# A change to a kernel

A Trainium2 kernel in raw Bass. Each change is traced through the code before it is run; then its result is given, and at the end why.

## The inputs

From the reference program:

~~~python
kernel_name = 'mk_prb_d2_jaxref_r4_0341c4'
~~~

The reference program's inputs, by name, type and shape:

~~~text
L0_attn_hidden_states: float32 [1, 4096, 256]
L0_attn_c_attn_w: float32 [256, 768]
L0_attn_c_attn_b: float32 [768]
L0_attn_c_proj_w: float32 [256, 256]
L0_attn_c_proj_b: float32 [256]
L0_ffn_kernel: bfloat16 [256, 256]
L0_ffn_input_scale: float32 [1]
L0_ffn_kernel_scale: float32 [1]
L0_ffn_bias: bfloat16 [256]
L1_attn_Wqkv: float32 [256, 768]
L1_attn_Wproj: float32 [256, 256]
L1_ffn_n1_w: float32 [256]
L1_ffn_n2_w: float32 [256]
L1_ffn_wq: float32 [256, 256]
L1_ffn_wk: float32 [256, 256]
L1_ffn_wv: float32 [256, 256]
L1_ffn_wo: float32 [256, 256]
L1_ffn_qn_w: float32 [16]
L1_ffn_kn_w: float32 [16]
L1_ffn_gate_w: float32 [4, 256]
L1_ffn_e0_up: float32 [512, 256]
L1_ffn_e0_down: float32 [256, 512]
L1_ffn_e1_w1: float32 [512, 256]
L1_ffn_e1_w2: float32 [512, 256]
L1_ffn_e1_down: float32 [256, 512]
L1_ffn_e2_l1: float32 [512, 256]
L1_ffn_e2_l2: float32 [512, 512]
L1_ffn_e2_l3: float32 [512, 512]
L1_ffn_e2_l4: float32 [256, 512]
L1_ffn_e3_down: float32 [256, 256]
L1_ffn_e3_up: float32 [512, 256]
L1_ffn_e3_out: float32 [256, 512]
~~~

## The kernel

This version passes the check below. Parts that the changes do not touch are left out, as marked.

~~~python
from contextlib import ExitStack
import numpy as np
import concourse.bass as bass
from concourse import mybir
F32 = mybir.dt.float32
BF16 = mybir.dt.bfloat16
F16 = mybir.dt.float16
U32 = mybir.dt.uint32
F32R = mybir.dt.float32r
ALU = mybir.AluOpType
ACT = mybir.ActivationFunctionType
AX = mybir.AxisListType
P = 128
TOKENS, DIM = 4096, 256
HEADS, HEAD_DIM = 16, 16
STRIP = 512
STRIPS = TOKENS // STRIP
BLOCKS = STRIP // P
DC = DIM // P
GROUP = 4
GROUPS = HEADS // GROUP
GCOL = 32
# ... lines 23 to 33 left out
LN_EPS = 1e-5
# ... lines 35 to 37 left out
QK = 2 * DIM
# ... lines 39 to 44 left out
        self.engine, self.sem, self.n = engine, sem, 0
    def then(self, instruction):
        instruction.then_inc(self.sem, 1)
        self.n += 1
    def settle(self):
        self.engine.wait_ge(self.sem, self.n)
def rows_of(dram, strip):
    return dram[strip * STRIP:(strip + 1) * STRIP, :].rearrange("(b p) n -> p b n", p=P)
# ... lines 53 to 55 left out
def products(pe, out_ap, left, right, chunks):
    pairs = [(l, r, c) for c in range(chunks) for l, r in ((0, 0), (0, 1), (1, 0))]
    for n, (l, r, c) in enumerate(pairs):
        m = pe.matmul(out_ap, left(l, c), right(r, c), start=(n == 0), stop=(n == len(pairs) - 1))
    return m
def _build(nc, ctx, d, out):
    pe, dve, act, pool, sp = nc.tensor, nc.vector, nc.scalar, nc.gpsimd, nc.sync
    def sem(name):
        return ctx.enter_context(nc.semaphore(name))
    def sbuf(stack, name, shape, dt=F32):
        return stack.enter_context(nc.sbuf_tensor(name, shape, dt))
    def scratch(name, shape, dt=F32):
        return nc.dram_tensor(name, shape, dt).ap()
    base_d = scratch("base_scratch", (TOKENS, DIM))
    x1_d = scratch("x1_scratch", (TOKENS, DIM))
    xn_d = scratch("xn_scratch", (TOKENS, DIM))
    parts_d = [[scratch(f"parts_scratch{a}_{s}", (QK, TOKENS)) for s in range(2)] for a in range(3)]
# ... lines 73 to 76 left out
    psum = ctx.enter_context(nc.psum_tensor("psum", [P, 8, 512], F32))
    ident = sbuf(ctx, "ident", [P, P])
    tri_query = sbuf(ctx, "tri_query", [P, P], BF16)
    consts_in = sem("consts_in")
    chain, pool_chain = Chain(dve, sem("dve_chain")), Chain(pool, sem("pool_chain"))
    w = {}
    def matrix(stack, name, src, n_in, n_out, first=0):
        shape = [P, n_in // P, n_out - first]
        high, low = sbuf(stack, name + "_high", shape, F32R), sbuf(stack, name + "_low", shape, F32R)
        w[name] = (high, low)
        view = src[:, first:n_out].rearrange("(c p) n -> p c n", p=P)
        return [(view[:, c, :], high[:, c, :], low[:, c, :]) for c in range(n_in // P)]
    def stage_end(finals):
        for engine in (pe, dve, act, pool, sp):
            for last_sem, value in finals:
                engine.wait_ge(last_sem, value)
    def newton(ve, rs, t):
        chain.then(dve.tensor_tensor(t, rs, rs, ALU.mult))
        chain.settle()
        chain.then(dve.tensor_tensor(t, t, ve, ALU.mult))
        chain.settle()
        chain.then(dve.tensor_scalar(t, t, -0.5, 1.5, ALU.mult, ALU.add))
        chain.settle()
        return dve.tensor_tensor(rs, rs, t, ALU.mult)
# ... lines 101 to 103 left out
    mask_k2 = sbuf(sparse_early, "mask_k2", [P, 2, 2 * P * STRIDE - STRIP], F16)
    eye2_h = sbuf(sparse_early, "eye2_h", [P, 2, P], F16)
    tri0_q2 = sbuf(sparse_early, "tri0_q2", [P, 2, P], F16)
    tri0_k2 = sbuf(sparse_early, "tri0_k2", [P, 2, P], F16)
    sparse_halves = ((eye2_h, "c_ident_h"), (mask_k2, "c_mask_k"), (tri0_q2, "c_tri0_q"), (tri0_k2, "c_tri0_k"))
    sparse_masks_in = sem("masks_sparse_in")
    SPARSE_MASKS = 16 * (1 + 2 * len(sparse_halves))
    def load_halves(tile, name, loaded):
        for odd in range(2):
# ... lines 113 to 126 stand in the diff
        qk_done, qk_copied, v_done, v_biased = sem("qk0_done"), sem("qk0_copied"), sem("v0_done"), sem("v0_biased")
        parts_turned, part_high_set, part_low_set = sem("parts0_turned"), sem("part0_high_set"), sem("part0_low_set")
        ones_filled, ones_stored = sem("ones_filled"), sem("ones_stored")
        strided_set, strided_stored = sem("strided_set"), sem("strided_stored")
        gemm8_done, y_copied, summed = sem("gemm8_done"), sem("y_copied"), sem("base_summed")
        stage = [sbuf(st1, f"stage1_{i}", [P, 3 * DIM]) for i in range(DC)]
        bqkv = sbuf(st1, "bqkv0", [P, 3 * DIM])
        bqk_t = sbuf(st1, "bqk_t", [P, QK // P])
        bproj = sbuf(st1, "bproj0", [P, DIM])
# ... lines 136 to 142 stand in the diff
        q8_b = sbuf(st1, "q8_b", [P, DC, STRIP])
        q8_c = sbuf(st1, "q8_c", [P, DC, STRIP])
        q8_x = sbuf(st1, "q8_x", [P, DC, STRIP], BF16)
        xns = [sbuf(st1, f"xn_s{i}", [P, BLOCKS, DIM]) for i in range(2)]
        xt = [(sbuf(st1, f"xt_high{i}", [P, DC, STRIP], F32R), sbuf(st1, f"xt_low{i}", [P, DC, STRIP], F32R)) for i in range(2)]
        xqs = [sbuf(st1, f"xq_s{i}", [P, DC, STRIP], BF16) for i in range(2)]
        qkns = [sbuf(st1, f"qkn_s{i}", [P, BLOCKS, QK]) for i in range(2)]
        ves = [sbuf(st1, f"ve_s{i}", [P, BLOCKS, HEADS * GCOL]) for i in range(2)]
# ... lines 151 to 168 stand in the diff
                              (kraw[:], d["L0_ffn_kernel"].rearrange("(c p) n -> p c n", p=P)),
                              (bias8[:], d["L0_ffn_bias"].partition_broadcast(P)),
                              (scales[:, 0:1], d["L0_ffn_input_scale"].partition_broadcast(P)),
                              (scales[:, 1:2], d["L0_ffn_kernel_scale"].partition_broadcast(P))):
                sp.dma_start(tile, src).then_inc(weights_in, 16)
# ... lines 174 to 213 stand in the diff
            for s in range(STRIPS):
                high_low = xt[s % 2]
                pe.wait_ge(xt_split, s + 1)
                for b in range(BLOCKS):
                    tok = slice(b * P, (b + 1) * P)
                    i = BLOCKS * s + b
                    if i >= 2:
                        pe.wait_ge(qk_copied, i - 1)
                    products(pe, psum[:, 4 + i % 2, :], lambda l, c: high_low[l][:, c, tok],
                             lambda r, c: wqkv[r][:, c, 0:QK], DC).then_inc(qk_done, 1)
                    half = b // 2
                    if b % 2 == 0 and s >= 1:
                        pe.wait_ge(y_copied, 2 * (s - 1) + half + 1)
                    m = products(pe, psum[:, 6 + half, b % 2 * DIM:(b % 2 + 1) * DIM], lambda l, c: high_low[l][:, c, tok],
# ... lines 228 to 247 stand in the diff
                    for b in (2 * half, 2 * half + 1):
                        for c in range(DC):
# ... lines 250 to 255 stand in the diff
                act.activation(small[:, 1, :], small[:, 0, :], ACT.Sqrt).then_inc(rooted, 1)
            def high(s):
                act.wait_ge(turned, s + 1)
# ... lines 259 to 265 stand in the diff
                    act.wait_ge(quantised, n)
                act.activation(q8_c[:, :, 0:width], q8_a[:, :, 0:width], ACT.Square).then_inc(squared, 1)
            def square_nans(n, width):
                act.wait_ge(marked, n + 1)
# ... lines 270 to 320 stand in the diff
                chain.then(newton(ve, rs, t))
                chain.settle()
                if s >= 2:
                    dve.wait_ge(turned, s - 1)
                for b in range(BLOCKS):
                    m = dve.tensor_scalar(xn[:, b, :], x[:, b, :], mv[:, b, 0:1], rs[:, b:b + 1], ALU.subtract, ALU.mult)
                    if b < BLOCKS - 1:
                        chain.then(m)
# ... lines 329 to 339 stand in the diff
                chain.settle()
                chain.then(dve.tensor_tensor(a, a, b, ALU.add))
                chain.settle()
                dve.tensor_tensor(a, a, b, ALU.subtract).then_inc(rounded, 1)
            def find_nans(n, width):
                c = q8_c[:, :, 0:width]
                dve.wait_ge(squared, n + 1)
                dve.tensor_scalar(c, c, FP8_FIRST_NAN ** 2, 3e38, ALU.is_ge, ALU.mult).then_inc(marked, 1)
            def write(n, width, out_tile):
                dve.wait_ge(rounded, n + 1)
# ... lines 350 to 362 stand in the diff
                dve.wait_ge(stage_in[c], 16)
                chain.then(dve.tensor_copy(wqkv[0][:, c, :], stage[c][:]))
                chain.settle()
                dve.tensor_tensor(wqkv[1][:, c, :], stage[c][:], wqkv[0][:, c, :].bitcast(F32), ALU.subtract).then_inc(wqkv_split, 1)
            dve.wait_ge(weights_in, 7 * 16)
# ... lines 368 to 380 stand in the diff
                        dve.wait_ge(v_stored[s % 2], 64 * (s // 2))
                    for i in range(2):
                        b = 2 * half + i
                        dve.tensor_tensor(
# ... lines 385 to 435 stand in the diff
            for s in range(STRIPS):
                if s + 1 < STRIPS:
                    base(s + 1)
                take_strided(s)
        embed_sp()
        embed_pe()
# ... lines 442 to 451 stand in the diff
        sparse = jobs == (0,)
        held = 4 if sparse else 8
        loads = 16 * (13 if sparse else 6)
        per_unit = loads + 32
        earlier = 0 if sparse else 4 * (16 * 13 + 32)
        groups = [(a, g) for a in jobs for g in range(GROUPS)]
        units = [(a, g, j if n % 2 == 0 else STRIPS - 1 - j) for n, (a, g) in enumerate(groups) for j in range(STRIPS)]
        sizes = [NSTR // P + 1 if sparse else BLOCKS * (j + 1) for _, _, j in units]
# ... lines 460 to 475 left out
        at = 0
        def emit_tiles(goal):
            nonlocal at
            while at < min(goal, len(ahead)):
                n, tile = ahead[at]
                first_tile = at == 0 or ahead[at - 1][0] != n
# ... lines 482 to 484 left out
                of_unit = at - 4 * (ends[n] - sizes[n])
                if of_unit == 5 and n >= 1:
                    order.append(("hand", n - 1, None))
                at += 1
                if at == 4 * ends[n]:
# ... lines 490 to 513 left out
        with ExitStack() as st:
# ... lines 515 to 556 left out
            def load_keys(queue, group, tokens, loaded):
                a, g = groups[group]
                for odd in range(2):
                    for i, (_, part) in enumerate(TERMS):
                        src = parts_d[a][part][DIM + g * GROUP * HEAD_DIM:DIM + (g + 1) * GROUP * HEAD_DIM, tokens]
                        first_row = odd * HALF + i * HEAD_DIM
                        queue.dma_start(keys[group % 2][first_row:first_row + HEAD_DIM, :, tokens].bitcast(F32),
                                        src.rearrange("(h o e) t -> o e h t", o=2, e=HEAD_DIM)[odd]).then_inc(loaded, 16)
# ... lines 565 to 567 left out
            def load_strided(g):
                for odd in range(2):
                    for i, (_, part) in enumerate(TERMS):
                        src = str_d[part][g * GROUP * HEAD_DIM:(g + 1) * GROUP * HEAD_DIM, :]
                        first_row = odd * HALF + i * HEAD_DIM
                        sp.dma_start(str_keys[g][first_row:first_row + HEAD_DIM, :, :].bitcast(F32),
                                     src.rearrange("(h o e) t -> o e h t", o=2, e=HEAD_DIM)[odd]).then_inc(str_in[g], 16)
                sp.dma_start(str_values[g][:], v_d[0][g].rearrange("(c p e) n -> p c e n", p=P, e=STRIDE)
                             [:, :, STRIDE - 1, :]).then_inc(str_in[g], 16)
            def attend_sp():
                def load_queries(n):
# ... lines 579 to 581 left out
                    for odd in range(2):
                        for i, (part, _) in enumerate(TERMS):
                            src = parts_d[a][part][g * GROUP * HEAD_DIM:(g + 1) * GROUP * HEAD_DIM, j * STRIP:(j + 1) * STRIP]
                            first_row = odd * HALF + i * HEAD_DIM
                            sp.dma_start(queries[n % held][first_row:first_row + HEAD_DIM, :, :].bitcast(F32),
                                         src.rearrange("(h o e) t -> o e h t", o=2, e=HEAD_DIM)[odd]).then_inc(queries_in[n % 8], 16)
                    if sparse:
                        for odd in range(2):
                            for i, (_, part) in enumerate(TERMS):
                                src = parts_d[a][part][DIM + g * GROUP * HEAD_DIM:DIM + (g + 1) * GROUP * HEAD_DIM, j * STRIP:(j + 1) * STRIP]
                                first_row = odd * HALF + i * HEAD_DIM
                                sp.dma_start(keys[n % held][first_row:first_row + HEAD_DIM, :, :].bitcast(F32),
                                             src.rearrange("(h o e) t -> o e h t", o=2, e=HEAD_DIM)[odd]).then_inc(queries_in[n % 8], 16)
                        sp.dma_start(values[n % held][:], v_d[a][g, j * STRIP:(j + 1) * STRIP, :].rearrange("(b p) n -> p b n", p=P)).then_inc(queries_in[n % 8], 16)
                def load_split(i):
                    tiles, loaded, chunks = splits
                    src, high, _ = chunks[i]
                    if i >= 2:
                        sp.wait_ge(split_done, i - 1)
                    sp.dma_start(tiles[i % 2][:, 0:high.shape[1]], src).then_inc(loaded[i % 2], 16)
# ... lines 602 to 615 left out
                for kind, n, what in order:
# ... lines 617 to 626 left out
                    elif kind == "out":
# ... lines 628 to 630 left out
                        sp.dma_start(rows_of(ao_d[a], j)[:, :, cols], aos[n % 2][:]).then_inc(ao_stored[n % 2], 16)
# ... lines 632 to 639 left out
            def attend_pe():
                def rows(h, n):
                    return slice(h % 2 * HALF, h % 2 * HALF + n)
                def add_masks(banks, mask, start, stop):
                    for part in range(2):
                        for odd, bank in banks:
                            own = slice(odd * HALF, (odd + 1) * HALF)
                            addend = mask[own, part, :]
                            if bank.shape[1] > addend.shape[1]:
                                addend = addend.unsqueeze(1).broadcast_to([HALF, BLOCKS, P])
                            m = pe.matmul(bank, eye2[own, part, :], addend, start=start and part == 0, stop=stop and part == 1)
# ... lines 651 to 655 left out
                for kind, n, what in order:
# ... lines 657 to 661 left out
                    if kind in ("tile", "hand", "out"):
                        e = side_at[kind, n, what]
                        bank = psum[:, 5 + e % 3, :]
                        if e >= 3:
                            pe.wait_ge(side_freed, e - 2)
                    if kind == "tile":
# ... lines 668 to 684 left out
                        else:
                            width = (b + 1) * P if kc == j else STRIP
                            m = pe.matmul(bank[:, 0:width], q[rows(h, TROWS), h // 2, b * P:(b + 1) * P],
                                          k[rows(h, TROWS), h // 2, kc * STRIP:kc * STRIP + width], start=True, stop=True)
                        m.then_inc(side_filled, 1)
                    elif kind == "hand":
                        pe.wait_ge(negated, past + n + 1)
                        pe.transpose(bank[0:MROWS * GROUP * BLOCKS, 0:P], neg_parts[n % 2][:].bitcast(F32).rearrange("p o s h b -> p (o s h b)"),
                                     ident[:]).then_inc(side_filled, 1)
                    elif kind == "out":
                        pe.wait_ge(pv_copied, past + n + 1)
                        for b in range(BLOCKS):
                            m = pe.transpose(bank[:, b * P:(b + 1) * P], outs[n % 2][:, b * P:(b + 1) * P], ident[:])
# ... lines 698 to 702 left out
                    elif kind == "score":
# ... lines 704 to 710 left out
                        pair = [psum[:, at2, :], psum[:, at2 + 1, :]]
                        if not sparse:
                            diagonal = c >= BLOCKS * j
                            first_col = max(0, c - BLOCKS * j) * P
                            for odd in range(2):
                                own, full = rows(odd, SROWS), pair[odd]
# ... lines 717 to 729 left out
                        else:
                            add_masks(list(enumerate(pair)), tri0_k2, True, False)
                            for b in range(BLOCKS):
                                at = b * P
# ... lines 734 to 760 left out
            def attend_act():
                if sparse:
                    act.wait_ge(bias_set, 1)
                for n, (a, g, j) in enumerate(units):
                    for c in range(sizes[n]):
# ... lines 766 to 769 left out
                        for half in range(2):
# ... lines 771 to 775 left out
                            act.activation(probs[i % 6][:, :, first_col:STRIP], psum[:, at2:at2 + 2, first_col:STRIP],
                                           ACT.Exp, scale=SCALE, **extra).then_inc(exp_done, 1)
# ... lines 778 to 780 left out
                    act.activation(outs[n % 2][:], psum[:, 4, :], ACT.Copy).then_inc(pv_copied, 1)
            def attend_dve():
# ... lines 783 to 793 left out
                for kind, n, what in order:
                    if kind == "tile":
# ... lines 796 to 800 left out
                        if kc in ("strided", j):
                            width, mask = STRIP, None
# ... lines 803 to 805 left out
                            else:
                                width = (b + 1) * P
# ... lines 808 to 819 left out
                    elif kind == "negate":
# ... lines 821 to 825 left out
                        high = n3[:, :, 0].rearrange("p o h b -> p h o b")
                        low = n3[:, :, 1].rearrange("p o h b -> p h o b")
# ... lines 828 to 832 left out
                        dve.tensor_tensor(low, negs, high.bitcast(F32), ALU.subtract).then_inc(negated, 1)
                    elif kind == "hand":
# ... lines 835 to 838 left out
                        dve.tensor_copy(neg_rows[n % 2][:], psum[0:MROWS * GROUP * BLOCKS, 5 + e % 3, 0:P]).then_inc(side_freed, 1)
                    elif kind == "out":
# ... lines 841 to 843 left out
                        turned = bank.rearrange("p (b h n) -> p b h n", b=BLOCKS, n=GCOL)
# ... lines 845 to 848 left out
                        dve.tensor_tensor(aos[n % 2][:].rearrange("p b (h n) -> p b h n", h=GROUP), turned[:, :, :, 0:HEAD_DIM],
                                          r[:].unsqueeze(3).broadcast_to([P, BLOCKS, GROUP, HEAD_DIM]), ALU.mult).then_inc(side_freed, 1)
            def attend_pool():
                tiles, loaded, chunks = splits
                def load(group):
                    if group == 1:
                        pool.wait_ge(weighed, ends[0])
                    else:
                        pool.wait_ge(weighed, ends[STRIPS * (group - 1) - 1])
                    load_keys(pool, group, slice(0, TOKENS), keys_in[group % 2])
                    load_values(pool, group)
# ... lines 860 to 863 left out
                for i, (src, high, low) in enumerate(chunks):
                    part = tiles[i % 2][:, 0:high.shape[1]]
# ... lines 866 to 868 left out
                    pool.tensor_tensor(low, part, high.bitcast(F32), ALU.subtract).then_inc(split_done, 1)
# ... lines 870 to 883 left out
        chunk for name, src, n_out in (("wproj0", d["L0_attn_c_proj_w"], DIM), ("w_rotary", d["L1_attn_Wqkv"], 3 * DIM),
                                       ("w_moe_qkv", d["moe_qkv"], 3 * DIM))
        for chunk in matrix(middle_early, name, src, DIM, n_out)]), 0)
    with sparse_early, middle_early, ExitStack() as st3:
        weights_in = sem("middle_weights_in")
        base_in, ao_in = ([sem(f"{k}{i}") for i in range(2)] for k in ("base_in", "ao0_in"))
        x1_stored, xn_stored = ([sem(f"{k}{i}") for i in range(2)] for k in ("x1_stored", "xn1_stored"))
        v_stored = [sem(f"v{i}_stored") for i in (1, 2)]
        parts_stored = [sem(f"parts1_{i}_stored") for i in range(2)]
        ones_set = sem("v1_ones_set")
        ao_turned, ao_high_set, ao_split = sem("ao_turned"), sem("ao_high_set"), sem("ao_split")
        x1_done, x1_summed, var_ready, rooted, normed = (
# ... lines 896 to 898 left out
        head_copied, head_squared, head_summed, scaled, heads_ready = (
            sem("head_copied"), sem("head_squared"), sem("head_summed"), sem("heads_scaled"), sem("heads_ready"))
        v_done, v_copied = sem("v1_done"), sem("v1_copied")
        parts_turned, part_high_set, part_low_set = sem("parts1_turned"), sem("part1_high_set"), sem("part1_low_set")
# ... lines 903 to 906 left out
        xs = [sbuf(st3, f"base_in{i}", [P, BLOCKS, DIM]) for i in range(2)]
        aos = [sbuf(st3, f"ao_in{i}", [P, BLOCKS, DIM]) for i in range(2)]
        aot = (sbuf(st3, "aot_high", [P, DC, STRIP], F32R), sbuf(st3, "aot_low", [P, DC, STRIP], F32R))
        xns = [sbuf(st3, f"xn1_s{i}", [P, BLOCKS, DIM]) for i in range(2)]
        hs = sbuf(st3, "h_s", [P, BLOCKS, DIM])
        xts = [(sbuf(st3, f"xt1_high{i}", [P, DC, STRIP], F32R), sbuf(st3, f"xt1_low{i}", [P, DC, STRIP], F32R)) for i in range(2)]
        qkns = [sbuf(st3, f"qkn1_s{i}", [P, BLOCKS, QK]) for i in range(3)]
        ves = [sbuf(st3, f"ve1_s{i}", [P, BLOCKS, HEADS * GCOL]) for i in range(2)]
        st_, mv = sbuf(st3, "ln1_stats", [P, BLOCKS, 6]), sbuf(st3, "ln1_mv", [P, BLOCKS, 2])
# ... lines 916 to 923 left out
        parts = [tuple(sbuf(st3, f"part1_{i}_{k}", [P, QK // P, STRIP], F32R) for k in ("high", "low")) for i in range(2)]
# ... lines 925 to 939 left out
        def pair(kind, n, half):
            at = 2 * (pair_at[kind, n, half] % 2)
            return psum[:, at:at + 2, :]
# ... lines 943 to 950 left out
        def middle_sp():
            def load(s):
                if s >= 2:
                    sp.wait_ge(x1_stored[s % 2], 16 * (s // 2))
                    sp.wait_ge(normed, s - 1)
                sp.dma_start(xs[s % 2][:], rows_of(base_d, s)).then_inc(base_in[s % 2], 16)
                if s >= 2:
                    sp.wait_ge(ao_turned, s - 1)
                sp.dma_start(aos[s % 2][:], rows_of(ao_d[0], s)).then_inc(ao_in[s % 2], 16)
            def store_x(s):
                sp.wait_ge(x1_summed, 2 * (s + 1))
                sp.dma_start(rows_of(x1_d, s), xs[s % 2][:]).then_inc(x1_stored[s % 2], 16)
                sp.wait_ge(normed, s + 1)
                sp.dma_start(rows_of(xn_d, s), xns[s % 2][:]).then_inc(xn_stored[s % 2], 16)
            def store_v(s, a):
                sp.wait_ge(v_copied, 8 * s + 4 * a)
                for g in range(GROUPS):
                    dst = v_d[a][g, s * STRIP:(s + 1) * STRIP, :].rearrange("(b p) n -> p b n", p=P)
                    sp.dma_start(dst, ves[a - 1][:, :, g * GROUP * GCOL:(g + 1) * GROUP * GCOL]).then_inc(v_stored[a - 1], 16)
            def store_parts(s, a):
                k = parts_at[s, a]
                sp.wait_ge(part_low_set, 2 * (k + 1))
                for i in range(2):
                    dst = parts_d[a][i][:, s * STRIP:(s + 1) * STRIP].rearrange("(m p) t -> p m t", p=P)
                    sp.dma_start(dst, parts[k % 2][i][:].bitcast(F32)).then_inc(parts_stored[k % 2], 16)
            load(0)
            for tile, src in ((n1[:], d["L1_ffn_n1_w"].partition_broadcast(P)),
# ... lines 978 to 980 left out
                sp.dma_start(tile, src).then_inc(weights_in, 16)
# ... lines 982 to 994 left out
        def middle_pe():
            def wait_pair(kind, n, half):
                at = pair_at[kind, n, half]
                if at >= 2:
# ... lines 999 to 1003 left out
                    else:
                        pe.wait_ge(part_low_set, 2 * k + which + 1)
# ... lines 1006 to 1010 left out
            def turn_attention(s):
                wait_pair("ao", s, 0)
                pe.wait_ge(ao_in[s % 2], 16 * (s // 2 + 1))
                turn(aos[s % 2], pair("ao", s, 0)).then_inc(ao_turned, 1)
# ... lines 1015 to 1023 left out
            def turn_x(s):
                wait_pair("x", s, 0)
                pe.wait_ge(normed, s + 1)
                turn(xns[s % 2], pair("x", s, 0)).then_inc(x_turned, 1)
                wait_pair("x", s, 1)
                pe.wait_ge(h_ready, s + 1)
                turn(hs, pair("x", s, 1)).then_inc(x_turned, 1)
            def project(s, a, weight):
                xt = xts[a - 1]
                pe.wait_ge(x_split, 2 * s + a)
                for b in range(BLOCKS):
# ... lines 1035 to 1046 left out
                    products(pe, psum[:, 4 + b % 2, :], lambda l, c: xt[l][:, c, tok],
                             lambda r, c: weight[r][:, c, 0:QK], DC).then_inc(qk_done, 1)
# ... lines 1049 to 1092 left out
            def root(kind, s):
                at = root_at[kind, s]
                act.wait_ge(var_ready, at + 1)
                which = hsmall if kind == "heads" else small
                act.activation(which[:, 1, :], which[:, 0, :], ACT.Sqrt).then_inc(rooted, 1)
# ... lines 1098 to 1245 left out
                    dve.tensor_tensor(low_part[:, fs, :], pair("parts", k, half), high[:, fs, :].bitcast(F32), ALU.subtract).then_inc(part_low_set, 1)
# ... lines 1247 to 1319 left out
    for tile, src in ((wo[:], d["L1_ffn_wo"].rearrange("(c p) n -> p c n", p=P)[:, :, MASKED:DIM]),
                      (wp[:], d["L1_attn_Wproj"].rearrange("(c p) n -> p c n", p=P)),
                      (n2[:], d["L1_ffn_n2_w"].partition_broadcast(P)), (lower[:], d["c_lower"])):
# ... lines 1323 to 1333 left out
        var_ready, rooted, xf_ready, summed = sem("var2_ready"), sem("rooted2"), sem("xf_ready"), sem("end_summed")
# ... lines 1335 to 1352 left out
        turn_bank = psum[:, 0:2, :]
# ... lines 1354 to 1717 left out
    part = np.arange(P)[:, None]
# ... lines 1719 to 1764 left out
~~~

## The check

Each version is built for the chip and then run in the instruction-level simulator with its race detector on. The run must end, and the outputs must be finite and agree with the reference within bounds. A version can fail by a data race, a semaphore race, a deadlock, NaN or inf, wrong values, a read of memory that it has not written, or a refusal by the build. The simulator fills memory that was never written with NaN and refuses most reads of bytes that still belong to an earlier tile.

## Change 1, to the kernel above

~~~diff
--- before.py
+++ after.py
@@ -113,14 +113,15 @@
             sp.dma_start(tile[odd * HALF:(odd + 1) * HALF, :, :],
                          d[name][:, 0:tile.shape[2]].rearrange("(a r) n -> r a n", r=HALF)).then_inc(loaded, 16)
     with ExitStack() as st1:
-        weights_in, base_stored = sem("embed_weights_in"), [sem(f"base_stored{i}") for i in range(3)]
+        weights_in, base_stored = sem("embed_weights_in"), [sem(f"base_stored{i}") for i in range(4)]
         stage_in = [sem(f"wqkv_in{i}") for i in range(DC)]
-        x_in = [sem(f"x_in{i}") for i in range(3)]
+        x_in = [sem(f"x_in{i}") for i in range(4)]
         v_stored = [sem(f"v0_stored{i}") for i in range(2)]
-        parts_stored = sem("parts0_stored")
+        parts_stored = [sem(f"parts0_{i}_stored") for i in range(2)]
         ones_set, based = sem("v0_ones_set"), sem("based")
         var_ready, rooted, normed = sem("var0_ready"), sem("rooted0"), sem("normed0")
         turned, xt_high_set, xt_split = sem("xn_turned"), sem("xt_high_set"), sem("xt_split")
+        xt_rounded, scaled = sem("fp8_xt_rounded"), sem("fp8_scaled")
         wqkv_split = sem("wqkv_split")
         rounded, squared, marked, nan_squared, quantised = (
             sem("fp8_rounded"), sem("fp8_squared"), sem("fp8_marked"), sem("fp8_nan_squared"), sem("fp8_quantised"))
@@ -136,7 +137,7 @@
         kraw = sbuf(st1, "fp8_w_raw", [P, DC, DIM], BF16)
         bias8 = sbuf(st1, "fp8_bias", [P, DIM], BF16)
         scales = sbuf(st1, "fp8_scales", [P, 2])
-        xs = [sbuf(st1, f"x_in{i}", [P, BLOCKS, DIM]) for i in range(3)]
+        xs = [sbuf(st1, f"x_in{i}", [P, BLOCKS, DIM]) for i in range(4)]
         recip = sbuf(st1, "fp8_recip", [P, 2])
         product8 = sbuf(st1, "fp8_product", [P, 1])
         q8_a = sbuf(st1, "q8_a", [P, DC, STRIP])
@@ -151,18 +152,22 @@
         ys = [sbuf(st1, f"y_s{i}", [P, 2, DIM], BF16) for i in range(2)]
         st_, mv = sbuf(st1, "ln_stats", [P, BLOCKS, 6]), sbuf(st1, "ln_mv", [P, BLOCKS, 2])
         small = sbuf(st1, "ln_small", [P, 4, BLOCKS])
-        part_high, part_low = (sbuf(st1, f"part_0_{k}", [P, QK // P, STRIP], F32R) for k in ("high", "low"))
+        parts = [[sbuf(st1, f"part_0_{k}{i}", [P, QK // P, STRIP], F32R) for k in ("high", "low")] for i in range(2)]
         strided = sbuf(st1, "strided_parts", [P, 2, DC, STRIP // STRIDE])
         ones = sbuf(st1, "ones", [P, MROWS * PAIRS * TOKENS // P])
         wqkv = (sbuf(st1, "wqkv0_high", [P, DC, 3 * DIM], F32R), sbuf(st1, "wqkv0_low", [P, DC, 3 * DIM], F32R))
         kq = sbuf(st1, "fp8_w", [P, DC, DIM], BF16)
-        def pair(n):
-            at = 2 * (n % 2)
-            return psum[:, at:at + 2, :]
+        turn_bank = psum[:, 0:2, :]
+        def part_bank(f):
+            return psum[:, 2 + f % 2, :]
         def embed_sp():
+            def load(n):
+                if n >= 4:
+                    sp.wait_ge(base_stored[n % 4], 16 * (n // 4))
+                sp.dma_start(xs[n % 4][:], rows_of(d["L0_attn_hidden_states"], n)).then_inc(x_in[n % 4], 16)
             for tile, name in ((ident, "c_ident"), (tri_query, "c_tri_query")):
                 sp.dma_start(tile[:], d[name]).then_inc(consts_in, 16)
-            sp.dma_start(xs[0][:], rows_of(d["L0_attn_hidden_states"], 0)).then_inc(x_in[0], 16)
+            load(0)
             for tile, src in ((bqkv[:], d["L0_attn_c_attn_b"].partition_broadcast(P)),
                               (bqk_t[:], d["bias_by_feature"]),
                               (bproj[:], d["L0_attn_c_proj_b"].partition_broadcast(P)),
@@ -174,40 +179,48 @@
             w_view = d["L0_attn_c_attn_w"].rearrange("(c p) n -> p c n", p=P)
             for c in range(DC):
                 sp.dma_start(stage[c][:], w_view[:, c, :]).then_inc(stage_in[c], 16)
+            load(1)
             sp.dma_start(mask_q[:], d["c_mask_q"]).then_inc(sparse_masks_in, 16)
             for tile, name in sparse_halves:
                 load_halves(tile, name, sparse_masks_in)
             sp.wait_ge(ones_filled, 1)
             sp.dma_start(ones_d.rearrange("s g t -> (s g t)").rearrange("(p n) -> p n", p=P), ones[:]).then_inc(ones_stored, 16)
             for s in range(STRIPS):
-                if s + 1 < STRIPS:
-                    n = s + 1
-                    if n >= 3:
-                        sp.wait_ge(base_stored[n % 3], 16 * (n // 3))
-                    sp.dma_start(xs[n % 3][:], rows_of(d["L0_attn_hidden_states"], n)).then_inc(x_in[n % 3], 16)
+                if s + 2 < STRIPS:
+                    load(s + 2)
                 sp.wait_ge(v_biased, 4 * (s + 1))
                 for g in range(GROUPS):
                     dst = v_d[0][g, s * STRIP:(s + 1) * STRIP, :].rearrange("(b p) n -> p b n", p=P)
                     sp.dma_start(dst, ves[s % 2][:, :, g * GROUP * GCOL:(g + 1) * GROUP * GCOL]).then_inc(v_stored[s % 2], 16)
-                sp.wait_ge(part_low_set, 2 * (s + 1))
-                for i, part in enumerate((part_high, part_low)):
-                    dst = parts_d[0][i][:, s * STRIP:(s + 1) * STRIP].rearrange("(m p) t -> p m t", p=P)
-                    sp.dma_start(dst, part[:].bitcast(F32)).then_inc(parts_stored, 16)
+                for half in range(2):
+                    sp.wait_ge(part_low_set, 4 * s + 2 * half + 2)
+                    for i, part in enumerate(parts[s % 2]):
+                        dst = parts_d[0][i][half * DIM:(half + 1) * DIM, s * STRIP:(s + 1) * STRIP].rearrange("(m p) t -> p m t", p=P)
+                        sp.dma_start(dst, part[:, 2 * half:2 * half + 2, :].bitcast(F32)).then_inc(parts_stored[s % 2], 16)
                 sp.wait_ge(strided_set, 2 * (s + 1))
                 for i in range(2):
                     dst = str_d[i][:, s * (STRIP // STRIDE):(s + 1) * (STRIP // STRIDE)].rearrange("(m p) t -> p m t", p=P)
                     sp.dma_start(dst, strided[:, i, :, :]).then_inc(strided_stored, 16)
                 sp.wait_ge(summed, 2 * (s + 1))
-                sp.dma_start(rows_of(base_d, s), xs[s % 3][:]).then_inc(base_stored[s % 3], 16)
+                sp.dma_start(rows_of(base_d, s), xs[s % 4][:]).then_inc(base_stored[s % 4], 16)
         def embed_pe():
             def turn(s):
                 if s >= 1:
-                    pe.wait_ge(part_low_set, 2 * (s - 1) + 1)
+                    pe.wait_ge(xt_split, s)
+                    pe.wait_ge(xt_rounded, s)
                 pe.wait_ge(normed, s + 1)
                 for c in range(DC):
                     for b in range(BLOCKS):
-                        m = pe.transpose(pair(3 * s)[:, c, b * P:(b + 1) * P], xns[s % 2][:, b, c * P:(c + 1) * P], ident[:])
+                        m = pe.transpose(turn_bank[:, c, b * P:(b + 1) * P], xns[s % 2][:, b, c * P:(c + 1) * P], ident[:])
                 m.then_inc(turned, 1)
+            def turn_parts(s, half):
+                pe.wait_ge(qk_copied, BLOCKS * (s + 1))
+                for f in (2 * half, 2 * half + 1):
+                    if 4 * s + f >= 2:
+                        pe.wait_ge(part_low_set, 4 * s + f - 1)
+                    for b in range(BLOCKS):
+                        m = pe.transpose(part_bank(f)[:, b * P:(b + 1) * P], qkns[s % 2][:, b, f * P:(f + 1) * P], ident[:])
+                    m.then_inc(parts_turned, 1)
             pe.wait_ge(consts_in, 2 * 16)
             turn(0)
             pe.wait_ge(wqkv_split, DC)
@@ -228,20 +241,9 @@
                                  lambda r, c: wqkv[r][:, c, QK:QK + DIM], DC)
                     if b % 2 == 1:
                         m.then_inc(v_done, 1)
-                for half in range(2):
-                    n = 3 * s + 1 + half
-                    if half == 0 and s >= 1:
-                        pe.wait_ge(part_low_set, 2 * s)
-                    if half == 1:
-                        pe.wait_ge(xt_split, s + 1)
-                    pe.wait_ge(qk_copied, BLOCKS * (s + 1))
-                    for i in range(2):
-                        f = 2 * half + i
-                        for b in range(BLOCKS):
-                            m = pe.transpose(pair(n)[:, i, b * P:(b + 1) * P], qkns[s % 2][:, b, f * P:(f + 1) * P], ident[:])
-                    m.then_inc(parts_turned, 1)
                 if s + 1 < STRIPS:
                     turn(s + 1)
+                turn_parts(s, 0)
                 pe.wait_ge(quantised, s + 2)
                 for half in range(2):
                     pe.wait_ge(v_biased, 4 * s + 2 * half + 2)
@@ -250,6 +252,7 @@
                             m = pe.matmul(psum[:, 6 + half, b % 2 * DIM:(b % 2 + 1) * DIM], xqs[s % 2][:, c, b * P:(b + 1) * P],
                                           kq[:, c, :], start=(c == 0), stop=(c == DC - 1))
                     m.then_inc(gemm8_done, 1)
+                turn_parts(s, 1)
         def embed_act():
             def root(s):
                 act.wait_ge(var_ready, s + 1)
@@ -259,7 +262,23 @@
                 if s >= 2:
                     act.wait_ge(v_done, 2 * (s - 1))
                     act.wait_ge(rounded, s)
-                act.activation(xt[s % 2][0][:], pair(3 * s), ACT.Copy).then_inc(xt_high_set, 1)
+                act.activation(xt[s % 2][0][:], turn_bank, ACT.Copy).then_inc(xt_high_set, 1)
+            def round_xt(s):
+                act.wait_ge(turned, s + 1)
+                if s >= 1:
+                    act.wait_ge(scaled, s)
+                act.activation(q8_x[:], turn_bank, ACT.Copy).then_inc(xt_rounded, 1)
+            def scale_xt(s):
+                act.wait_ge(xt_rounded, s + 1)
+                act.wait_ge(quantised, s + 1)
+                act.activation(q8_a[:], q8_x[:], ACT.Copy, scale=recip[:, 0:1]).then_inc(scaled, 1)
+            def high_parts(s, half):
+                for f in (2 * half, 2 * half + 1):
+                    act.wait_ge(parts_turned, 4 * s + f + 1)
+                    if f == 0 and s >= 2:
+                        act.wait_ge(parts_stored[s % 2], 64 * (s // 2))
+                        act.wait_ge(strided_set, 2 * (s - 1))
+                    act.activation(parts[s % 2][0][:, f, :], part_bank(f), ACT.Identity, bias=bqk_t[:, f:f + 1]).then_inc(part_high_set, 1)
             def square(n, width):
                 act.wait_ge(rounded, n + 1)
                 if n >= 1:
@@ -270,51 +289,50 @@
                 act.activation(q8_c[:, :, 0:width], q8_c[:, :, 0:width], ACT.Square).then_inc(nan_squared, 1)
             root(0)
             high(0)
+            round_xt(0)
             square(0, DIM)
             square_nans(0, DIM)
             act.wait_ge(weights_in, 7 * 16)
+            scale_xt(0)
             for s in range(STRIPS):
                 for b in range(BLOCKS):
                     i = BLOCKS * s + b
                     act.wait_ge(qk_done, i + 1)
                     if b == 0 and s >= 2:
-                        act.wait_ge(parts_turned, 2 * (s - 1))
+                        act.wait_ge(parts_turned, 4 * (s - 1))
                     act.activation(qkns[s % 2][:, b, :], psum[:, 4 + i % 2, :], ACT.Copy).then_inc(qk_copied, 1)
                     if b == 1:
                         square(s + 1, STRIP)
-                        if s + 1 < STRIPS:
-                            root(s + 1)
-                    if b == 2:
-                        square_nans(s + 1, STRIP)
-                if s >= 1:
-                    act.wait_ge(parts_stored, 32 * s)
-                    act.wait_ge(strided_set, 2 * s)
-                for half in range(2):
-                    act.wait_ge(parts_turned, 2 * s + half + 1)
-                    for i in range(2):
-                        f = 2 * half + i
-                        act.activation(part_high[:, f, :], pair(3 * s + 1 + half)[:, i, :], ACT.Identity,
-                                       bias=bqk_t[:, f:f + 1]).then_inc(part_high_set, 1)
+                    if b == 2 and s + 1 < STRIPS:
+                        root(s + 1)
+                square_nans(s + 1, STRIP)
                 if s + 1 < STRIPS:
                     high(s + 1)
+                    round_xt(s + 1)
+                high_parts(s, 0)
+                if s + 1 < STRIPS:
+                    scale_xt(s + 1)
                 for half in range(2):
                     act.wait_ge(gemm8_done, 2 * s + half + 1)
                     if s >= 1:
                         act.wait_ge(summed, 2 * (s - 1) + half + 1)
                     act.activation(ys[half][:].rearrange("p b n -> p (b n)"), psum[:, 6 + half, :], ACT.Copy,
                                    scale=product8[:, 0:1]).then_inc(y_copied, 1)
+                high_parts(s, 1)
         def embed_dve():
             ve, sd, rs, t = (small[:, i, :] for i in range(4))
+            def moments(s):
+                x = xs[s % 4]
+                dve.wait_ge(x_in[s % 4], 16 * (s // 4 + 1))
+                for b in range(BLOCKS):
+                    chain.then(dve.bn_stats(st_[:, b, :], x[:, b, :]))
+                chain.settle()
+                for b in range(BLOCKS):
+                    chain.then(dve.bn_aggr(mv[:, b, :], st_[:, b, :]))
+                chain.settle()
+                dve.tensor_scalar(ve, mv[:, :, 1], LN_EPS, None, ALU.add).then_inc(var_ready, 1)
             def norm(s):
-                x, xn = xs[s % 3], xns[s % 2]
-                dve.wait_ge(x_in[s % 3], 16 * (s // 3 + 1))
-                for b in range(BLOCKS):
-                    chain.then(dve.bn_stats(st_[:, b, :], x[:, b, :]))
-                chain.settle()
-                for b in range(BLOCKS):
-                    chain.then(dve.bn_aggr(mv[:, b, :], st_[:, b, :]))
-                chain.settle()
-                dve.tensor_scalar(ve, mv[:, :, 1], LN_EPS, None, ALU.add).then_inc(var_ready, 1)
+                x, xn = xs[s % 4], xns[s % 2]
                 dve.wait_ge(rooted, s + 1)
                 chain.then(dve.reciprocal(rs, sd))
                 chain.settle()
@@ -329,11 +347,10 @@
                 m.then_inc(normed, 1)
             def low(s):
                 dve.wait_ge(xt_high_set, s + 1)
-                dve.tensor_tensor(xt[s % 2][1][:], pair(3 * s), xt[s % 2][0][:].bitcast(F32), ALU.subtract).then_inc(xt_split, 1)
-            def round_fp8(n, src, scale_column, width):
+                dve.wait_ge(xt_rounded, s + 1)
+                dve.tensor_tensor(xt[s % 2][1][:], turn_bank, xt[s % 2][0][:].bitcast(F32), ALU.subtract).then_inc(xt_split, 1)
+            def round_fp8(width):
                 a, b = q8_a[:, :, 0:width], q8_b[:, :, 0:width]
-                chain.then(dve.tensor_scalar(a, src, recip[:, scale_column:scale_column + 1], None, ALU.mult))
-                chain.settle()
                 chain.then(dve.tensor_scalar(b.bitcast(U32), a.bitcast(U32), 0x7F800000, None, ALU.bitwise_and))
                 chain.settle()
                 chain.then(dve.tensor_scalar(b, b, 2.0 ** -6, 1.5 * 2.0 ** 20, ALU.max, ALU.mult))
@@ -350,13 +367,16 @@
                 dve.wait_ge(nan_squared, n + 1)
                 dve.scalar_tensor_tensor(out=out_tile, in0=q8_c[:, :, 0:width], scalar=0.0, in1=q8_a[:, :, 0:width],
                                          op0=ALU.mult, op1=ALU.add).then_inc(quantised, 1)
-            def quantise(s):
-                high, lo = xt[s % 2]
-                dve.wait_ge(xt_split, s + 1)
-                chain.then(dve.tensor_tensor(q8_x[:], high[:].bitcast(F32), lo[:].bitcast(F32), ALU.add))
-                chain.settle()
-                dve.wait_ge(quantised, s + 1)
-                round_fp8(s + 1, q8_x[:], 0, STRIP)
+            def low_parts(s, half):
+                for f in (2 * half, 2 * half + 1):
+                    dve.wait_ge(part_high_set, 4 * s + f + 1)
+                    if f == 0 and s >= 2:
+                        dve.wait_ge(parts_stored[s % 2], 64 * (s // 2))
+                        dve.wait_ge(strided_set, 2 * (s - 1))
+                    high, low_part = parts[s % 2]
+                    dve.scalar_tensor_tensor(out=low_part[:, f, :], in0=part_bank(f), scalar=bqk_t[:, f:f + 1],
+                                             in1=high[:, f, :].bitcast(F32), op0=ALU.add, op1=ALU.subtract).then_inc(part_low_set, 1)
+            moments(0)
             norm(0)
             low(0)
             for c in range(DC):
@@ -368,13 +388,23 @@
             chain.then(dve.tensor_tensor(product8[:], scales[:, 0:1], scales[:, 1:2], ALU.mult))
             chain.then(dve.reciprocal(recip[:], scales[:]))
             chain.settle()
-            round_fp8(0, kraw[:], 1, DIM)
+            chain.then(dve.tensor_scalar(q8_a[:, :, 0:DIM], kraw[:], recip[:, 1:2], None, ALU.mult))
+            chain.settle()
+            round_fp8(DIM)
             find_nans(0, DIM)
             write(0, DIM, kq[:])
-            quantise(0)
             dve.wait_ge(ones_set, 2)
             for s in range(STRIPS):
                 vt = ves[s % 2]
+                dve.wait_ge(scaled, s + 1)
+                round_fp8(STRIP)
+                if s >= 1:
+                    low_parts(s - 1, 1)
+                if s + 1 < STRIPS:
+                    moments(s + 1)
+                find_nans(s + 1, STRIP)
+                if s + 1 < STRIPS:
+                    norm(s + 1)
                 for half in range(2):
                     dve.wait_ge(v_done, 2 * s + half + 1)
                     if half == 0 and s >= 2:
@@ -385,51 +415,37 @@
                             vt[:, b, :].rearrange("p (h n) -> p h n", n=GCOL)[:, :, 0:HEAD_DIM],
                             psum[:, 6 + half, i * DIM:(i + 1) * DIM].rearrange("p (h n) -> p h n", n=HEAD_DIM),
                             bqkv[:, QK:QK + DIM].rearrange("p (h n) -> p h n", n=HEAD_DIM), ALU.add).then_inc(v_biased, 1)
-                    if half == 0:
-                        if s + 1 < STRIPS:
-                            norm(s + 1)
-                        find_nans(s + 1, STRIP)
                 if s >= 2:
                     dve.wait_ge(gemm8_done, 2 * (s - 1))
                 write(s + 1, STRIP, xqs[s % 2][:])
-                for half in range(2):
-                    for i in range(2):
-                        f = 2 * half + i
-                        dve.wait_ge(part_high_set, 4 * s + f + 1)
-                        if half == 0 and i == 0 and s >= 1:
-                            dve.wait_ge(parts_stored, 32 * s)
-                            dve.wait_ge(strided_set, 2 * s)
-                        m = dve.scalar_tensor_tensor(out=part_low[:, f, :], in0=pair(3 * s + 1 + half)[:, i, :], scalar=bqk_t[:, f:f + 1],
-                                                     in1=part_high[:, f, :].bitcast(F32), op0=ALU.add, op1=ALU.subtract)
-                    m.then_inc(part_low_set, 1)
                 if s + 1 < STRIPS:
                     low(s + 1)
+                low_parts(s, 0)
                 for half in range(2):
                     y = ys[half]
                     dve.wait_ge(y_copied, 2 * s + half + 1)
                     chain.then(dve.tensor_tensor(y[:], y[:], bias8[:].unsqueeze(1).broadcast_to([P, 2, DIM]), ALU.add))
                     chain.settle()
                     dve.wait_ge(based, s + 1)
-                    x_half = xs[s % 3][:, 2 * half:2 * half + 2, :]
+                    x_half = xs[s % 4][:, 2 * half:2 * half + 2, :]
                     dve.tensor_tensor(x_half, x_half, y[:], ALU.add).then_inc(summed, 1)
-                if s + 1 < STRIPS:
-                    quantise(s + 1)
+            low_parts(STRIPS - 1, 1)
         def embed_pool():
             pool.memset(ones[:], 1.0).then_inc(ones_filled, 1)
             for tile in ves:
                 pool.memset(tile[:], 1.0).then_inc(ones_set, 1)
             def base(s):
                 pool.wait_ge(normed, s + 1)
-                x = xs[s % 3]
+                x = xs[s % 4]
                 for b in range(BLOCKS):
                     m = pool.tensor_tensor(x[:, b, :], x[:, b, :], bproj[:], ALU.add)
                 m.then_inc(based, 1)
             def take_strided(s):
-                pool.wait_ge(part_low_set, 2 * (s + 1))
+                pool.wait_ge(part_low_set, 4 * (s + 1))
                 pool.wait_ge(part_high_set, 4 * (s + 1))
                 if s >= 1:
                     pool.wait_ge(strided_stored, 32 * s)
-                for i, part in enumerate((part_high, part_low)):
+                for i, part in enumerate(parts[s % 2]):
                     pool.tensor_copy(strided[:, i, :, :], part[:, DC:2 * DC, STRIDE - 1::STRIDE].bitcast(F32)).then_inc(strided_set, 1)
             pool.wait_ge(weights_in, 7 * 16)
             base(0)
@@ -442,10 +458,10 @@
         embed_act()
         embed_dve()
         embed_pool()
-        stage_end([(gemm8_done, 2 * STRIPS), (y_copied, 2 * STRIPS), (summed, 2 * STRIPS), (part_low_set, 2 * STRIPS), (ones_stored, 16),
+        stage_end([(gemm8_done, 2 * STRIPS), (y_copied, 2 * STRIPS), (summed, 2 * STRIPS), (part_low_set, 4 * STRIPS), (ones_stored, 16),
                    (strided_set, 2 * STRIPS), (strided_stored, 32 * STRIPS), (sparse_masks_in, SPARSE_MASKS),
-                   (v_stored[0], 64 * 4), (v_stored[1], 64 * 4), (parts_stored, 32 * STRIPS),
-                   (base_stored[0], 16 * 3), (base_stored[1], 16 * 3), (base_stored[2], 16 * 2)])
+                   (v_stored[0], 64 * 4), (v_stored[1], 64 * 4), (parts_stored[0], 64 * 4), (parts_stored[1], 64 * 4)]
+                  + [(base_stored[i], 16 * 2) for i in range(4)])
     queries_in, ao_stored = [sem(f"queries_in{i}") for i in range(8)], [sem(f"aos_stored{i}") for i in range(2)]
     pv_copied, negated = sem("pv_copied"), sem("negated")
     def attend(jobs, stage, splits, past):
~~~

### Trace

1. The diff, hunk by hunk.
 - Semaphores: `base_stored` and `x_in` go from 3 to 4, `parts_stored` becomes two by parity, and `xt_rounded` and `scaled` are new.
 - SBUF: `xs` has 4 slots; `part_high`/`part_low` become `parts[2][high, low]`.
 - PSUM: `pair(n)` over banks 0-3 becomes `turn_bank` (0, 1) and `part_bank(f)` (2, 3).
 - SP: `load(n)` runs two strips ahead; parts are stored per half.
 - PE: `turn` has new waits; `turn_parts(s, half)` is split around the fp8 product.
 - ACT: `round_xt`, `scale_xt` and `high_parts` are added, and the loop is reordered.
 - DVE: `moments` is split from `norm`, `round_fp8` loses its multiply, `quantise` goes, `low_parts` is added.
 - Pool: slot indices and counts. Stage end: new totals.

2. Turn banks. PE writes banks 0-1 in `turn(s)` after `pe.wait_ge(xt_split, s)` and `pe.wait_ge(xt_rounded, s)`. ACT reads in `high(s)` and `round_xt(s)`, each after `turned >= s+1`. DVE reads in `low(s)` after `xt_high_set >= s+1` and `xt_rounded >= s+1`, so both ACT reads are complete. For s=1, PE needs strip 0's split and rounding. No two engines meet in these banks.

3. Part banks. Let F = 4s+f. PE writes bank 2+F%2 after `part_low_set >= F-1`, so index F-2 has been read. ACT waits `parts_turned >= F+1`; DVE waits `part_high_set >= F+1`. Trips: F=2 needs 1, F=4 needs 3, F=31 needs 30. The PSUM page of the Trainium skill makes two engines in one bank and quadrant an error; here each bank passes PE, ACT, DVE, PE by semaphore.

4. Part tiles in SBUF. ACT and DVE at f=0, s>=2 wait `parts_stored[s % 2] >= 64*(s//2)`. One strip stores 2 halves × 2 tiles × 16 = 64. For s=2 this is strip 0 entire; for s=7, 192 covers strips 1, 3, 5. Can strip s itself contribute to that count? Its stores need `part_low_set >= 4s+2`, which comes after the wait. The full count is therefore unambiguous. Pool's reader is covered by `strided_set >= 2*(s-1)`, which is strips through s-2.

5. Half stores. SP waits `4*s + 2*half + 2`: for s=0, 2 then 4. That proves f=0,1 then f=2,3 in low, and high through `part_high_set`. The source `part[:, 2*half:2*half+2, :]` is [128,2,512]; the destination has 256 rows rearranged to [128,2,512]. Row order matches the former whole store. Pool waits `4 * (s + 1)` on both counters before its copy of `DC:2*DC`, f=2,3.

6. Input slots. `load(4)` waits `base_stored[0] >= 16`, strip 0's store; `load(7)` waits slot 3 at 16. Totals are 8/4 = 2 stores per slot, hence 32, agreeing with stage end. Loads 0 and 1 precede the loop and loads 2..7 come from `s + 2 < STRIPS`. The store follows `summed`, which follows `based` and `normed`, so every reader and writer of the old strip is finished.

7. Statistics. `moments(s+1)` rewrites `mv`, last read by the final `tensor_scalar` of `norm(s)`, whose increment is on `normed`, not on the chain. Is that read ordered? `low(s)` has run in between and waits `xt_high_set`, which follows `turned`, which follows `normed >= s+1`. Ordered. `ve` is read in `newton`, which settles. ACT's `root(s+1)` writes `sd` only after `var_ready >= s+2`, after the settled reciprocal of strip s.

8. fp8 buffers. `round_xt(s)` writes `q8_x` after `scaled >= s`. `scale_xt(s)` reads it after `xt_rounded >= s+1`, and writes `q8_a` after `quantised >= s+1`, i.e. after `write(s)`. At s=0 this is the kernel weights' write, which also follows the settled `recip`. DVE waits `scaled >= s+1` before `round_fp8`. `q8_b`: its last read is under `rounded`, which ACT's square waits for before `quantised` can rise, so the next pass is ordered. `q8_c`: `square(n)` retains `quantised >= n`.

9. Values. Formerly bf16 of high + low; now bf16 of the same PSUM value directly. Those agree apart from any residue of the split. The product is `recip[:, 0:1]` times bf16 in fp32, the same column 0 for activations; column 1 is used for the kernel before the loop. `Copy` with a per-partition scale is the form `product8[:, 0:1]` takes, and the ScalarE page allows a [128,1] pointer scale. The scale operand is not new in kind.

10. Deadlock at startup. DVE: `moments(0)`, `norm(0)` needing `root(0)`, `low(0)` needing `high(0)` and `round_xt(0)`. ACT runs exactly root, high, round, then `square(0)`, which needs `rounded >= 1`, given after `low(0)` and the weight split. Then `write(0)`, `scale_xt(0)`, `scaled = 1`. Closed.

11. Deadlock, trip s=1. DVE: `scaled >= 2` came in ACT's trip 0. `low_parts(0, 1)` needs `part_high_set` 3 and 4, from ACT's end of trip 0; PE's `turn_parts(0, 1)` needs `part_low_set` 1 and 2, from DVE's trip 0. `moments(2)` needs `load(2)` at SP's trip 0. ACT's `square(2)` after copy 1 needs `rounded >= 3`, already given. `root(2)` after copy 2 needs `var_ready >= 3`, given before `find_nans` waits. `square_nans(2)` needs `marked >= 3`, then norm, v, and `write(2)`. PE's `turn(2)` needs `normed >= 3`, ahead of v in DVE. ACT then does `high(2)`, `round_xt(2)`, `high_parts(1, 0)`. The latter needs PE's F=4 with `part_low_set >= 3`, given at the top of DVE's trip. No cycle.

12. Middle and last trips. For s=4, `moments(5)` needs SP's trip 3 to begin, so trip 2 to finish: that needs `part_low_set >= 12`, from DVE's trip 3; `strided_set >= 6`, from Pool after `base(3)`; and `summed >= 6`. All are earlier. `low_parts(4, 0)` needs strip 2's stores, also SP's trip 2. At s=7 no moments, norm, turn or scale occurs; `scaled` ends at 8 and DVE asks at most 8. PE asks `quantised >= 9`, and n=0..8 gives nine. `low_parts(7, 1)` after the loop brings `part_low_set` to 32, matching `4 * STRIPS`. SP's last trip then completes.

13. `qkns` reuse. ACT waits `parts_turned >= 4*(s-1)`: for s=2, 4, strip 0's four features. Correct under the new count of one increment per feature.

14. Space. Growth is 4 KiB for `xs` and 16 KiB for parts. Printed stage tiles come to about 150 KiB, `ones` and `strided` being small. The sparse masks depend on `STRIDE` in lines left out; a total near 208 KiB does not look likely but cannot be formed. Five more semaphores are taken; the total cannot be counted from printed lines.

15. Names. `turn_bank`, `parts` and `scaled` are rebound later in `_build`, but the embed functions run before that. `pair`, `part_high` and `quantise` have no remaining use in the printed embed code.

16. Weighing. No fault was found. The riskiest new access is the bank 2/3 reuse across split turns, closed by `pe.wait_ge(part_low_set, 4 * s + f - 1)`; next is ACT's write of `q8_a`, closed by `act.wait_ge(quantised, s + 1)`. What remains is an unseen space or semaphore total. The forecast is a pass.

Verdict before the run: it passes the check (chance of passing: 88 in 100).

### Result

The version passed the check.

## Why change 1 passed

A near version failed with a data race:

~~~text
PsumBankConflict: PSUM bank conflict (core 0): DVE READ(psum) and the earlier Activation READ(psum) both use PSUM bank 0, partitions 0-31, and nothing orders them: the earlier instruction is Activation instruction #3 and engine DVE is only synchronized with Activation instructions through #2.
Prior Instruction I-1002 : ACT Activation wait:S[xn_turned]>=1 out=[dt.bfloat16@q8_x_set:[[1024, 128], [1, 1024]]] in=[dt.float32@psum_set:[[4096, 128], [1, 1024]], 0, 1, 0] func=ActivationFunctionType.Copy  update:S[fp8_xt_rounded]++1
[cut]
~~~

From that version to this one:

~~~diff
--- before.py
+++ after.py
@@ -309,7 +309,7 @@
                 if s + 1 < STRIPS:
                     high(s + 1)
+                    round_xt(s + 1)
                 high_parts(s, 0)
                 if s + 1 < STRIPS:
-                    round_xt(s + 1)
                     scale_xt(s + 1)
                 for half in range(2):
@@ -348,4 +348,5 @@
             def low(s):
                 dve.wait_ge(xt_high_set, s + 1)
+                dve.wait_ge(xt_rounded, s + 1)
                 dve.tensor_tensor(xt[s % 2][1][:], turn_bank, xt[s % 2][0][:].bitcast(F32), ALU.subtract).then_inc(xt_split, 1)
             def round_fp8(width):
~~~

The easiest place to break is banks 0-1. In `turn_bank` ACT now reads twice, in `high(s)` and then `round_xt(s)`, and DVE reads once in `low(s)`. All three are released by the same PE turn, so `xt_high_set` alone orders DVE after ACT's first read only. The line that closes the gap is `dve.wait_ge(xt_rounded, s + 1)`.

The near version lacked that wait. Its message names ACT instruction #3, a `Copy` into `q8_x` that increments `fp8_xt_rounded`: `round_xt(0)`. ACT's first three instructions are `root(0)`, `high(0)` and `round_xt(0)`, so DVE "only synchronized with Activation instructions through #2" means through `high(0)`. The DVE instruction is cut from the message; it is likely the subtract in `low(0)`.

The rule comes from the message and the PSUM skill page alike: two engines in one bank and quadrant collide, two reads included.

Before the change ACT's only read of that bank pair for the turn was `high`, which `xt_high_set` covered; the fp8 input came from the split tiles in SBUF.

PE's next turn waits for both `xt_split` and `xt_rounded`, so the banks are not overwritten early.

The trace in hindsight. The forecast was right. Step 2 decided it: it lists both ACT reads and closes DVE's read with `xt_high_set >= s+1` and `xt_rounded >= s+1`, the latter being the line the near version lacked. Step 16 ranked banks 2/3 as the riskiest access, while the run shows trouble in banks 0-1, which step 2 had covered.



Step 14 rested on left-out lines for the sparse masks and the semaphore total; the build's success settles both. The startup and loop cycles of steps 10 to 12 are settled for the simulator. Behaviour on a chip is not run.

To carry over. When a change adds a second read of a PSUM bank on one engine, check that another engine's read of that bank is ordered against the second read too, since two reads also collide.
